# Semaphore thresholds reworked so that no wait starts from zero: the stepped wait helper, expert-weight load and output counter, running expert count, fills counter, and two reuse waits

A Trainium2 kernel in raw Bass, reviewed for correctness before it was run.

## The reference

~~~python
import numpy as np
import jax
import jax.numpy as jnp
def _softmax(x, axis=-1):
    return jax.nn.softmax(x, axis=axis)
def _gelu(x):
    return jax.nn.gelu(x, approximate=True)
def _silu(x):
    return jax.nn.silu(x)
def _sigmoid(x):
    return jax.nn.sigmoid(x)
def _layernorm(x, axis=-1, eps=1e-05):
    m = jnp.mean(x, axis=axis, keepdims=True)
    v = jnp.var(x, axis=axis, keepdims=True)
    return (x - m) / jnp.sqrt(v + eps)
def _scatter_add(tgt, idx, src, axis=0):
    return tgt.at[idx].add(src)
def _segment_sum(src, seg, n):
    return jax.ops.segment_sum(src, seg, n)
kernel_name = 'mk_perceiver_d1_seqx_r4_9be328'
def setup_inputs(seed: int=0):
    np.random.seed(seed)
    _w = jnp.asarray
    def _rec_inputs():
        import jax
        import jax.numpy as jnp
        _rk = jax.random.key(seed)
        x = 7.22e-05 + 1 * jax.random.normal(jax.random.fold_in(_rk, 1), (16, 64, 256), jnp.float32)
        _lenS = 64 - jax.random.randint(jax.random.fold_in(_rk, 7), (16,), 0, max(1, 64 // 4) + 1, jnp.int32)
        _lenS2 = 1601 - jax.random.randint(jax.random.fold_in(_rk, 8), (16,), 0, max(1, 1601 // 4) + 1, jnp.int32)
        _ctx_1024P = jax.random.normal(jax.random.fold_in(_rk, 11), (16, 16, 256), jnp.float32)
        _ctx_1024c = jax.random.dirichlet(jax.random.fold_in(_rk, 511), 0.3 * jnp.ones((16,), jnp.float32), (16, 1601))
        _ctx_1024t = jnp.einsum('bsk,bkd->bsd', _ctx_1024c, _ctx_1024P)
        _ctx_1024t = _ctx_1024t * jax.lax.rsqrt(jnp.mean(jnp.square(_ctx_1024t)) + 1e-12) * 0.953939
        ctx_1024 = 4.13588e-05 + 0.999923 * (_ctx_1024t + 0.3 * jax.random.normal(jax.random.fold_in(_rk, 611), (16, 1601, 256), jnp.float32))
        return (x, ctx_1024)
    x, ctx_1024 = _rec_inputs()
    def _L0_xattn_setup():
        import jax, jax.numpy as jnp
        import numpy as np
        D_MODEL = 256
        H = 16
        D_K = D_MODEL // H
        key = jax.random.key(seed)
        ks = jax.random.split(key, 11)
        B, S = (4, 512)
        scale = 1.0 / np.sqrt(D_MODEL)
        return {'Q': jax.random.normal(ks[0], (B, S, D_MODEL), jnp.float32), 'K': jax.random.normal(ks[1], (B, S, D_MODEL), jnp.float32), 'V': jax.random.normal(ks[2], (B, S, D_MODEL), jnp.float32), 'Wq': jax.random.normal(ks[3], (D_MODEL, D_MODEL), jnp.float32) * scale, 'bq': jnp.zeros((D_MODEL,), jnp.float32), 'Wk': jax.random.normal(ks[4], (D_MODEL, D_MODEL), jnp.float32) * scale, 'bk': jnp.zeros((D_MODEL,), jnp.float32), 'Wv': jax.random.normal(ks[5], (D_MODEL, D_MODEL), jnp.float32) * scale, 'bv': jnp.zeros((D_MODEL,), jnp.float32), 'Wo': jax.random.normal(ks[6], (D_MODEL, D_MODEL), jnp.float32) * scale, 'bo': jnp.zeros((D_MODEL,), jnp.float32)}
    _L0_xattn_all = _L0_xattn_setup()
    _L0_xattn_in = {k: v for k, v in _L0_xattn_all.items() if k in ('Wq', 'bq', 'Wk', 'bk', 'Wv', 'bv', 'Wo', 'bo')}
    del _L0_xattn_all
    def _L0_attn_setup():
        import jax, jax.numpy as jnp
        import numpy as np
        import math
        DIM = 256
        N_HEADS = 16
        HEAD_DIM = DIM // N_HEADS
        def get_sin_cos(seq_len, dim):
            theta = 10000.0 ** (-jnp.arange(0, dim, 2, dtype=jnp.float32) / dim)
            position = jnp.arange(seq_len, dtype=jnp.float32)
            freqs = position[:, None] * theta[None, :]
            emb = jnp.concatenate([jnp.sin(freqs), jnp.cos(freqs)], axis=-1)
            sin = emb[None, None]
            cos = emb[None, None]
            return (sin, cos)
        def rotate_half(x):
            x1, x2 = (x[..., ::2], x[..., 1::2])
            return jnp.concatenate([-x2, x1], axis=-1)
        def apply_rope(q, k):
            sin, cos = get_sin_cos(q.shape[2], q.shape[-1])
            q = q * cos + rotate_half(q) * sin
            k = k * cos + rotate_half(k) * sin
            return (q, k)
        key = jax.random.key(seed)
        ks = jax.random.split(key, 3)
        B, L, D = (2, 512, DIM)
        x = jax.random.normal(ks[0], (B, L, D), dtype=jnp.float32)
        Wqkv = jax.random.normal(ks[1], (D, 3 * D), dtype=jnp.float32) * (1.0 / math.sqrt(D))
        bqkv = jnp.zeros((3 * D,), dtype=jnp.float32)
        Wout = jax.random.normal(ks[2], (D, D), dtype=jnp.float32) * (1.0 / math.sqrt(D))
        bout = jnp.zeros((D,), dtype=jnp.float32)
        return {'x': x, 'Wqkv': Wqkv, 'bqkv': bqkv, 'Wout': Wout, 'bout': bout}
    _L0_attn_all = _L0_attn_setup()
    _L0_attn_in = {k: v for k, v in _L0_attn_all.items() if k in ('Wqkv', 'bqkv', 'Wout', 'bout')}
    del _L0_attn_all
    def _L0_ffn_setup():
        import jax, jax.numpy as jnp
        import numpy as np
        H = 256
        E = 8
        B, S = (4, 512)
        key = jax.random.key(seed)
        k1, k2, k3, k4 = jax.random.split(key, 4)
        x = jax.random.normal(k1, (B, S, H), dtype=jnp.float32)
        wg = jax.random.normal(k2, (H, E), dtype=jnp.float32) * 0.02
        W = jax.random.normal(k3, (E, H, H), dtype=jnp.float32) * 0.02
        b = jax.random.normal(k4, (E, H), dtype=jnp.float32) * 0.02
        return {'x': x, 'wg': wg, 'W': W, 'b': b}
    _L0_ffn_all = _L0_ffn_setup()
    _L0_ffn_in = {k: v for k, v in _L0_ffn_all.items() if k in ('wg', 'W', 'b')}
    del _L0_ffn_all
    return {'x': x, 'ctx_1024': ctx_1024, 'L0_xattn_Wq': _L0_xattn_in['Wq'], 'L0_xattn_bq': _L0_xattn_in['bq'], 'L0_xattn_Wk': _L0_xattn_in['Wk'], 'L0_xattn_bk': _L0_xattn_in['bk'], 'L0_xattn_Wv': _L0_xattn_in['Wv'], 'L0_xattn_bv': _L0_xattn_in['bv'], 'L0_xattn_Wo': _L0_xattn_in['Wo'], 'L0_xattn_bo': _L0_xattn_in['bo'], 'L0_attn_Wqkv': _L0_attn_in['Wqkv'], 'L0_attn_bqkv': _L0_attn_in['bqkv'], 'L0_attn_Wout': _L0_attn_in['Wout'], 'L0_attn_bout': _L0_attn_in['bout'], 'L0_ffn_wg': _L0_ffn_in['wg'], 'L0_ffn_W': _L0_ffn_in['W'], 'L0_ffn_b': _L0_ffn_in['b']}
def reference(x, ctx_1024, L0_xattn_Wq, L0_xattn_bq, L0_xattn_Wk, L0_xattn_bk, L0_xattn_Wv, L0_xattn_bv, L0_xattn_Wo, L0_xattn_bo, L0_attn_Wqkv, L0_attn_bqkv, L0_attn_Wout, L0_attn_bout, L0_ffn_wg, L0_ffn_W, L0_ffn_b):
    import jax
    import jax.numpy as jnp
    def _L0_xattn_ref(Q, K, V, Wq, bq, Wk, bk, Wv, bv, Wo, bo):
        import jax, jax.numpy as jnp
        import numpy as np
        D_MODEL = 256
        H = 16
        D_K = D_MODEL // H
        B, S, _ = Q.shape
        def proj(x, W, b):
            return (x @ W.T + b).reshape(B, -1, H, D_K).transpose(0, 2, 1, 3)
        q = proj(Q, Wq, bq)
        k = proj(K, Wk, bk)
        v = proj(V, Wv, bv)
        scores = jnp.einsum('bhqd,bhkd->bhqk', q, k) / jnp.sqrt(jnp.float32(D_K))
        attn = jax.nn.softmax(scores, axis=-1)
        ctx = jnp.einsum('bhqk,bhkd->bhqd', attn, v)
        ctx = ctx.transpose(0, 2, 1, 3).reshape(B, S, H * D_K)
        return ctx @ Wo.T + bo
    def _L0_attn_ref(x, Wqkv, bqkv, Wout, bout):
        import jax, jax.numpy as jnp
        import numpy as np
        import math
        DIM = 256
        N_HEADS = 16
        HEAD_DIM = DIM // N_HEADS
        def get_sin_cos(seq_len, dim):
            theta = 10000.0 ** (-jnp.arange(0, dim, 2, dtype=jnp.float32) / dim)
            position = jnp.arange(seq_len, dtype=jnp.float32)
            freqs = position[:, None] * theta[None, :]
            emb = jnp.concatenate([jnp.sin(freqs), jnp.cos(freqs)], axis=-1)
            sin = emb[None, None]
            cos = emb[None, None]
            return (sin, cos)
        def rotate_half(x):
            x1, x2 = (x[..., ::2], x[..., 1::2])
            return jnp.concatenate([-x2, x1], axis=-1)
        def apply_rope(q, k):
            sin, cos = get_sin_cos(q.shape[2], q.shape[-1])
            q = q * cos + rotate_half(q) * sin
            k = k * cos + rotate_half(k) * sin
            return (q, k)
        B, L, D = x.shape
        H, Hd = (N_HEADS, HEAD_DIM)
        qkv = (x @ Wqkv + bqkv).reshape(B, L, 3, H, Hd)
        q, k, v = (qkv[:, :, 0], qkv[:, :, 1], qkv[:, :, 2])
        q = q.transpose(0, 2, 1, 3)
        k = k.transpose(0, 2, 1, 3)
        v = v.transpose(0, 2, 1, 3)
        q, k = apply_rope(q, k)
        scores = jnp.einsum('bhqd,bhkd->bhqk', q, k) / math.sqrt(Hd)
        probs = jax.nn.softmax(scores, axis=-1)
        out = jnp.einsum('bhqk,bhkd->bhqd', probs, v)
        out = out.transpose(0, 2, 1, 3).reshape(B, L, D)
        return out @ Wout + bout
    def _L0_ffn_ref(x, wg, W, b):
        import jax, jax.numpy as jnp
        import numpy as np
        H = 256
        E = 8
        B, S = (4, 512)
        Bb, Ss, Hh = x.shape
        Ee = wg.shape[1]
        T = Bb * Ss
        C = T // Ee
        xt = x.reshape(T, Hh)
        logits = xt @ wg
        probs = jax.nn.softmax(logits, axis=-1)
        idx = jnp.argmax(probs, axis=-1)
        mask = jax.nn.one_hot(idx, Ee, dtype=xt.dtype)
        locations = jnp.cumsum(mask, axis=0) - mask
        mask = mask * (locations < C).astype(xt.dtype)
        gate = jnp.sum(probs * mask, axis=-1)
        loc_s = jnp.sum(locations * mask, axis=-1).astype(jnp.int32)
        loc_oh = jax.nn.one_hot(loc_s, C, dtype=xt.dtype)
        dispatch = mask[:, :, None] * loc_oh[:, None, :]
        combine = gate[:, None, None] * dispatch
        exp_in = jnp.einsum('tec,th->ech', dispatch, xt)
        exp_out = jnp.einsum('ech,efh->ecf', exp_in, W) + b[:, None, :]
        out = jnp.einsum('tec,ecf->tf', combine, exp_out)
        return out.reshape(Bb, Ss, Hh)
    x = x + _L0_xattn_ref(_layernorm(x, axis=-1), ctx_1024, ctx_1024, L0_xattn_Wq, L0_xattn_bq, L0_xattn_Wk, L0_xattn_bk, L0_xattn_Wv, L0_xattn_bv, L0_xattn_Wo, L0_xattn_bo)
    x = x + _L0_attn_ref(_layernorm(x, axis=-1), L0_attn_Wqkv, L0_attn_bqkv, L0_attn_Wout, L0_attn_bout)
    x = x + _L0_ffn_ref(_layernorm(x, axis=-1), L0_ffn_wg, L0_ffn_W, L0_ffn_b)
    return x
_drawn_inputs = setup_inputs
def setup_inputs(seed=0):
    import zlib
    import numpy as np
    out = dict(_drawn_inputs(seed))
    spreads = {'L0_xattn_bq': (0.0, 0.332),
     'L0_xattn_bk': (0.0, 0.8),
     'L0_xattn_bv': (0.0, 0.1),
     'L0_xattn_bo': (0.0, 0.1),
     'L0_attn_bqkv': (0.0, 0.1),
     'L0_attn_bout': (0.0, 0.1)}
    factors = {'L0_ffn_b': 8.0}
    for name, (base, spread) in spreads.items():
        noise = np.random.default_rng([zlib.crc32(name.encode()), seed]).standard_normal(out[name].shape)
        drawn = base * np.exp(spread * noise) if base else spread * noise
        out[name] = jnp.asarray(drawn.astype(out[name].dtype))
    for name, factor in factors.items():
        out[name] = (out[name] * factor).astype(out[name].dtype)
    return out
~~~

## The kernel before

This version passed the check below.

Parts that the change does not touch are left out, as marked.

~~~python
import numpy as np
import concourse.bass as bass
from concourse import mybir
from contextlib import ExitStack
P = 128
D = 256
KT = D // P
HEADS = 16
DH = D // HEADS
B = 16
SQ = 64
SK = 1601
NCH = -(-SK // P)
SKP = SK + SK % 2
LAST = SK - (NCH - 1) * P
HP = HEADS // 2
TILES = B * SQ // P
E = 8
CAP = B * SQ // E
EPS = 1e-5
VW = 66
OW = 65
NPAR = 4
NSB = 3
C_ID, C_TRI, C_MASK, C_J, C_DESC, C_ROPE = 0, 128, 256, 264, 266, 274
NCONST = C_ROPE + 2 * DH
NPIECE = -(-SK // 512)
KUNITS = KT * NPIECE
VUNITS = -(-NCH // 2)
MUNITS = HP * NPIECE
NF = KUNITS + VUNITS + MUNITS + 2
F_V, F_M, F_S = KUNITS, KUNITS + VUNITS, KUNITS + VUNITS + MUNITS
SLOTS = [list(range(2 * k, 2 * k + 2)) for k in range(4)]
_m = F_M
for _k in range(4, NCH):
    _take = 3 if _k < 8 else 4
    SLOTS.append(([F_V + _k - 4] if _k - 4 < VUNITS else []) + list(range(_m, _m + _take)))
    _m += _take
SLOTS[-1] += [F_S, F_S + 1]
GPS_CHUNKS = [7, 8, 9, 10, 11, 12]
DVE_CHUNKS = [k for k in range(NCH) if k not in GPS_CHUNKS]
def piece(n):
    return n * 512, min(512, SK - n * 512)
def keys_of(k):
    return k * P, (P if k < NCH - 1 else LAST)
ONES2 = float(np.array([0x3F803F80], np.uint32).view(np.float32)[0])
class Step:
    def __init__(self, i, u):
        self.i, self.u, self.par = i, u, u % 2
        self.front = i is not None or u < B
        self.attend = i is not None or 1 <= u <= B
        self.tail = i is not None or u >= 2
    def at(self, n, c):
        return n * self.u + c if self.i is None else self.i * (2 * n) + (n * self.u + c)
    def half(self, c):
        return self.u // 2 + c if self.i is None else self.i + (self.u // 2 + c)
def wait(eng, sem, step, n, c):
    if step.i is None and n * step.u + c <= 0:
        return
    assert n * step.u + c >= 0
    eng.wait_ge(sem, step.at(n, c))
def run_steps(eng, emit, upto, last):
    emit(Step(None, 0))
    emit(Step(None, 1))
    with eng.Fori(0, (upto - 2) // 2) as i:
        emit(Step(i, 2))
        emit(Step(i, 3))
    for u in range(upto, last):
        emit(Step(None, u))
def last_use(k, slots_now, slots_before):
    for j in range(k - 1, -1, -1):
        if slots_now[j] == slots_now[k]:
            return j
    n = len(slots_before)
    for j in range(n - 1, -1, -1):
        if slots_before[j] == slots_now[k]:
            return j - n
    raise ValueError(k)
POS = {f: n for n, f in enumerate(f for slot in SLOTS for f in slot)}
F_BANK = [n % 2 for n in range(NF)]
V_READ = POS[F_M - 1] + 1
S_BANK = [h % NSB for h in range(2 * NCH)]
P_SLOT = [[(k + par) % NPAR for k in range(NCH)] for par in range(2)]
F_PREV = [last_use(f, F_BANK, F_BANK) for f in range(NF)]
S_PREV = [last_use(h, S_BANK, S_BANK) for h in range(2 * NCH)]
P_PREV = [[last_use(k, P_SLOT[par], P_SLOT[1 - par]) for k in range(NCH)] for par in range(2)]
def build(nc, x, ctxT, wqT, wkT, wvT, bqk, woT, wqkv, wout, brows, wg, weT, be, consts, out):
    f32, bf16 = mybir.dt.float32, mybir.dt.bfloat16
    ALU, ACT, AX = mybir.AluOpType, mybir.ActivationFunctionType, mybir.AxisListType
    ctx = ExitStack()
    with ctx:
        def sb(name, shape, dt=f32):
            return ctx.enter_context(nc.sbuf_tensor(name, shape, dt))
        def sem(name):
            return ctx.enter_context(nc.semaphore(name))
# ... lines 96 to 100 left out
        ones_f = sb("ones_f", [P, P])
        half_neg = sb("half_neg", [P, TILES])
        x_all = sb("x_all", [P, TILES * D])
        att_all = sb("att_all", [P, TILES * D])
        cbuf = [sb(f"cbuf{p}", [P, KT, SK]) for p in range(2)]
        clow = [sb(f"clow{p}", [P, KT, SK], bf16) for p in range(2)]
# ... lines 107 to 136 left out
        q_dram = [nc.dram_tensor(f"q_parts{n}", [B, P, KT, P], bf16, kind="Internal").ap() for n in range(2)]
        st0 = sb("st0", [P, TILES, 6])
        mv0 = sb("mv0", [P, TILES, 2])
        ve0 = sb("ve0", [P, TILES])
        rs0 = sb("rs0", [P, TILES])
        wo_sb = sb("wo_sb", [P, KT, D])
        wqkv_sb = sb("wqkv_sb", [P, KT, 3 * D])
# ... lines 144 to 153 left out
        h1, att2 = room[:, 5120:5376], room[:, 5376:5632]
        att_b, xb = room[:, 5632:5888], room[:, 5888:6144]
        room1 = kstack[1][:, :, :].rearrange("p a n -> p (a n)").bitcast(f32)
        x1, x2, x2b, h2, y = (room1[:, n * D:(n + 1) * D] for n in range(5))
# ... lines 158 to 161 left out
        stats, mv, ve, rs = sb("stats", [P, 2, 6]), sb("mv", [P, 2, 2]), sb("ve", [P, 2]), sb("rs", [P, 2])
        lg, ex, eq, mask, keep, wgt, cum = (sb(n, [P, E]) for n in ("lg", "ex", "eq", "mask", "keep", "wgt", "cum"))
        one1 = sb("one1", [P, 6])
        wT = sb("wT", [E, P])
        ps_front = ctx.enter_context(nc.psum_tensor("ps_front", [P, 2, 512], f32))
        ps_score = ctx.enter_context(nc.psum_tensor("ps_score", [P, NSB, 512], f32))
        ps_out = ctx.enter_context(nc.psum_tensor("ps_out", [P, 2, 512], f32))
        ps_tile = ctx.enter_context(nc.psum_tensor("ps_tile", [P, 512], f32))
        ld_x, ld_c, ld_w, ld_wq, ld_b, ld_t, ld_e = (
            sem(n) for n in ("ld_x", "ld_c", "ld_w", "ld_wq", "ld_b", "ld_t", "ld_e"))
        ones_set, chain0, ve0_rdy, rs0_rdy = (sem(n) for n in ("ones_set", "chain0", "ve0_rdy", "rs0_rdy"))
        fills_set = sem("fills_set")
        h0_rdy, h0T_ps, h0T_rdy, q_ps, q_rdy, qbd_rdy, q_sent, w_rdy = (
            sem(n) for n in ("h0_rdy", "h0T_ps", "h0T_rdy", "q_ps", "q_rdy", "qbd_rdy", "q_sent", "w_rdy"))
# ... lines 176 to 182 left out
        plow_dve, plow_gps = sem("plow_dve"), sem("plow_gps")
        out_copied, out_summed, att_done = sem("out_copied"), sem("out_summed"), sem("att_done")
        ev = {n: sem("t_" + n) for n in (
            "att_b", "attT_ps", "attT", "o_ps", "xb", "x1", "st1", "ag1", "ve1", "rs1",
            "h1", "h1T_ps", "h1T", "qk_ps", "qk", "v_ps", "v", "rotA", "rotB", "rot",
            "rT_ps", "rT", "kbd", "s_ps0", "s_ps1", "smax0", "smax1", "sub0", "sub1", "sexp",
            "ssum", "srec", "pT_ps0", "pT_ps1", "pT0", "pT1", "pv_ps", "att2", "att2T_ps", "att2T",
            "w_ps", "x1b", "x2", "st2", "ag2", "ve2", "rs2", "h2", "h2T_ps", "h2T",
            "lg_ps", "lg", "lmax", "lneg", "eqd", "eqm", "mask", "ex", "gate", "loc_ps",
            "keep", "cum", "wgt", "wT_ps", "wT", "b_ps", "y0", "y", "out",
            "e_ps0", "e_ps1", "e_ps2", "e_ps3")}
        y_step = sem("t_y_step")
# ... lines 195 to 200 left out
        def _(sp):
            sp.dma_start(x_all[:, :].rearrange("p (t d) -> p t d", t=TILES),
                         x.rearrange("(t p) d -> p t d", p=P)).then_inc(ld_x, 16)
            sp.dma_start(wq_sb, wqT.rearrange("(k p) n -> p k n", p=P)).then_inc(ld_wq, 16)
            sp.dma_start(cbuf[0][:, :, :], ctxT[0].rearrange("(k p) n -> p k n", p=P)).then_inc(c_loaded[0], 16)
            def steps(step):
                par = step.par
                now, nxt = step.at(1, 0), step.at(1, 2)
                wait(sp, score_done, step, 2 * NCH, -2 * NCH)
                sp.wait_ge(q_sent, 32)
                for g, n in enumerate((0, 0, 1)):
                    src = q_dram[n][bass.ds(now, 1)] if step.i is not None else q_dram[n][step.u:step.u + 1]
                    for r in range(4):
                        sp.dma_start(qstack[par][32 * g:32 * g + 32, :, :]
                                     .rearrange("p (t r) c -> p r t c", r=4)[:, r],
                                     src[0, 32 * r:32 * r + 32]).then_inc(q_loaded, 16)
                for t in range(KT):
                    wait(sp, front_free, step, NF, NPIECE * (t + 1))
                    for g, src in enumerate((khigh, klow, khigh)):
                        for r in range(4):
                            sp.dma_start(kstack[par][32 * g:32 * g + 32, 4 * t + r, 0:SK],
                                         src[32 * r:32 * r + 32, t, :]).then_inc(k_stacked[t], 16)
                if step.i is not None or step.u + 2 < B:
                    wait(sp, front_done, step, NF, V_READ)
                    src = ctxT[nxt] if step.i is None else ctxT[bass.ds(nxt, 1)][0]
                    sp.dma_start(cbuf[par][:, :, :], src.rearrange("(k p) n -> p k n", p=P))\
                        .then_inc(c_loaded[par], 16)
            sp.wait_ge(q_ps, 4)
            sp.dma_start(cbuf[1][:, :, :], ctxT[1].rearrange("(k p) n -> p k n", p=P)).then_inc(c_loaded[1], 16)
            sp.wait_ge(qbd_rdy, 4)
            sp.dma_start(q_dram[0].rearrange("b p t c -> p b t c"), qbd_hi).then_inc(q_sent, 16)
            sp.dma_start(q_dram[1].rearrange("b p t c -> p b t c"), qbd_lo).then_inc(q_sent, 16)
            sp.wait_ge(q_sent, 32)
            run_steps(sp, steps, B - 2, B)
            sp.wait_ge(front_done, NF * (B - 1) + V_READ)
            for k in range(KT):
                sp.dma_start(we_sb[k].rearrange("p (e n) -> p e n", e=E),
                             weT.rearrange("e (k p) n -> k p e n", p=P)[k]).then_inc(ld_e, 16)
            with sp.Fori(0, TILES) as tile:
                row = sp.snap(tile * P)
                sp.wait_ge(ev["y"], tile + 1)
                sp.wait_ge(ld_x, 16)
                sp.dma_start(out[bass.ds(row, P), :], y[:, :]).then_inc(ev["out"], 16)
            sp.wait_ge(ev["out"], 16 * TILES)
        @block.gpsimd
        def _(pool):
            nc.gpsimd.memset(ones_f[:, :], 1.0).then_inc(ones_set, 1)
            nc.gpsimd.memset(half_neg[:, :], -0.5).then_inc(ones_set, 1)
            pool.dma_start(cst[:, :], consts).then_inc(ld_c, 16)
            pool.dma_start(w_f[0][:, :, :], wkT.rearrange("(k p) n -> p k n", p=P)).then_inc(ld_w, 16)
            pool.dma_start(w_f[1][:, :, :], wvT.rearrange("(k p) n -> p k n", p=P)).then_inc(ld_w, 16)
            pool.dma_start(bcol[:, :, :], bqk).then_inc(ld_b, 16)
            pool.dma_start(wo_sb[:, :, :], woT.rearrange("(k p) n -> p k n", p=P)).then_inc(ld_t, 16)
            pool.dma_start(wqkv_sb[:, :, :], wqkv.rearrange("(k p) n -> p k n", p=P)).then_inc(ld_t, 16)
            pool.dma_start(wout_sb[:, :, :], wout.rearrange("(k p) n -> p k n", p=P)).then_inc(ld_t, 16)
            pool.dma_start(wg_sb[:, :, :], wg.rearrange("(k p) n -> p k n", p=P)).then_inc(ld_t, 16)
            pool.dma_start(be_sb[:, :], be).then_inc(ld_t, 16)
            pool.dma_start(brow[:, :, :].rearrange("p a n -> p (a n)"), brows.partition_broadcast(P)).then_inc(ld_t, 16)
            pool.wait_ge(ones_set, 2)
            pool.wait_ge(ve0_rdy, 1)
            nc.gpsimd.tensor_tensor(rs0[:, :], ve0[:, :], half_neg[:, :], ALU.pow).then_inc(rs0_rdy, 1)
            def low_context(step, par):
                for k in range(KT):
                    for a, n in ((0, 801), (801, 800)):
# ... lines 265 to 287 left out
            run_steps(pool, steps, B - 2, B + 2)
            with pool.Fori(0, TILES) as tile:
                for n in range(2):
                    pool.wait_ge(ev[("ve1", "ve2")[n]], tile + 1)
# ... lines 292 to 294 left out
        def _(pe):
            pe.wait_ge(ld_c, 16)
            for t in range(TILES):
                pe.wait_ge(h0_rdy, t + 1)
                if t >= 2:
# ... lines 300 to 304 left out
            pe.wait_ge(ld_wq, 16)
            pe.wait_ge(h0T_rdy, TILES)
            for o in range(KT):
                for half in range(2):
                    for k, hT in enumerate((h0T, h0T2)):
                        mm = nc.tensor.matmul(ps_score[:, half, :] if o == 0 else ps_out[:, half, :],
                                              wq_sb[:, k, o * P:(o + 1) * P], hT[:, half * 512:half * 512 + 512],
                                              start=(k == 0), stop=(k == KT - 1))
                    mm.then_inc(q_ps, 1)
            pe.wait_ge(w_rdy, 4)
            def front_unit(step, f):
# ... lines 316 to 318 left out
                if f < F_V:
# ... lines 320 to 322 left out
                    for j, (w, c, k) in enumerate(terms):
                        rhs = clow[par][:, k, n0:n0 + nn] if c else c_high(par, k, n0, nn)
                        mm = nc.tensor.matmul(bank[:, 0:nn], w[0][:, k, t * P:(t + 1) * P], rhs,
                                              start=(j == 0), stop=(j == len(terms) - 1))
                elif f < F_M:
                    for a, c in enumerate(range(2 * (f - F_V), min(2 * (f - F_V) + 2, NCH))):
                        n0, nn = keys_of(c)
                        terms = [(w, hi, k) for k in range(KT) for w, hi in ((w_hi, 1), (w_lo, 1), (w_hi, 0))]
                        for j, (w, hi, k) in enumerate(terms):
                            lhs = c_high(par, k, n0, nn) if hi else clow[par][:, k, n0:n0 + nn]
                            mm = nc.tensor.matmul(bank[0:nn, a * D:(a + 1) * D], lhs, w[1][:, k, :],
                                                  start=(j == 0), stop=(j == len(terms) - 1))
                elif f < F_S:
# ... lines 336 to 340 left out
                    mm = nc.tensor.matmul(bank[:, 0:nn], qstack[par][0:96, hp, :], kstack[par][0:96, hp, n0:n0 + nn],
                                          start=True, stop=True)
                else:
                    wait(pe, shift_ready, step, 1, 1)
                    for j in range(4):
# ... lines 346 to 360 left out
            def weigh(step, k, back):
# ... lines 362 to 364 left out
                if k in GPS_CHUNKS:
                    wait(pe, plow_gps, step, len(GPS_CHUNKS), GPS_CHUNKS.index(k) + 1 - back * len(GPS_CHUNKS))
                else:
                    wait(pe, plow_dve, step, len(DVE_CHUNKS), DVE_CHUNKS.index(k) + 1 - back * len(DVE_CHUNKS))
                if k == 0:
                    wait(pe, out_copied, step, 1, -back)
                for hp in range(HP):
                    o = ps_out[:, hp // 4, (hp % 4) * OW:(hp % 4 + 1) * OW]
                    for part in range(2):
                        lhs = plow[slot][0:nn, hp * P:(hp + 1) * P] if part else p_high(slot, hp * P, P)[0:nn]
                        mm = nc.tensor.matmul(o, lhs, vstack[b][0:nn, k, hp, 0:OW],
                                              start=(k == 0 and part == 0 and hp % 4 == 0),
                                              stop=(k == NCH - 1 and part == 1 and hp % 4 == 3),
                                              skip_group_check=True)
                mm.then_inc(pv_done, 1)
            def steps(step):
                for k in range(NCH):
                    if k >= 2 and step.attend:
                        weigh(step, k - 2, 1)
                    if k < 2 and step.tail:
                        weigh(step, NCH - 2 + k, 2)
                    if step.attend:
                        if k == 0:
                            if step.i is None and step.u == 1:
                                pe.wait_ge(fills_set, 7)
                            wait(pe, front_free, step, NF, 0)
                        score_half(step, 2 * k)
                        score_half(step, 2 * k + 1)
                    if step.front:
                        if k == 0:
                            pe.wait_ge(c_loaded[step.par], step.half(1) * 16)
                            wait(pe, clow_done, step, 4, 4)
                        for f in SLOTS[k]:
                            front_unit(step, f)
            run_steps(pe, steps, B, B + 2)
            def transposes(src, n, need, free, done, tile):
                pe.wait_ge(ev[need], tile + 1)
                if free is not None:
                    pe.wait_ge(ev[free[0]], tile + free[1])
                for j in range(n):
                    mm = nc.tensor.transpose(ps_tile[:, j * P:(j + 1) * P], src[:, j * P:(j + 1) * P], ident)
                mm.then_inc(ev[done], 1)
            def product(lhsT, rhs, n, need, free, done, tile):
                pe.wait_ge(ev[need], tile + 1)
                if free is not None:
                    pe.wait_ge(ev[free], tile + 1)
                for k in range(KT):
                    mm = nc.tensor.matmul(ps_tile[:, 0:n], lhsT[:, k, :], rhs(k), start=(k == 0), stop=(k == KT - 1))
                mm.then_inc(ev[done], 1)
            pe.wait_ge(ld_t, 16 * 6)
            pe.wait_ge(ld_e, 16 * KT)
            pe.wait_ge(ones_set, 2)
            with pe.Fori(0, TILES) as tile:
                transposes(att_b, 2, "att_b", ("y", 0), "attT_ps", tile)
                product(attT, lambda k: wo_sb[:, k, :], D, "attT", None, "o_ps", tile)
                transposes(h1, 2, "h1", None, "h1T_ps", tile)
                product(h1T, lambda k: wqkv_sb[:, k, 0:2 * D], 2 * D, "h1T", None, "qk_ps", tile)
                product(h1T, lambda k: wqkv_sb[:, k, 2 * D:3 * D], D, "qk", None, "v_ps", tile)
                transposes(rot, 4, "rot", ("v", 1), "rT_ps", tile)
                for g in range(2):
                    pe.wait_ge(ev["kbd"], tile + 1)
                    if g == 1:
                        pe.wait_ge(ev["sub0"], tile + 1)
                    for b in range(2):
                        mm = nc.tensor.matmul(ps_tile[64 * b:64 * b + 64, :], qkT[:, g, 64 * b:64 * b + 64], kbd[:, g, b, :],
                                              start=True, stop=True)
                    mm.then_inc(ev[f"s_ps{g}"], 1)
                for g in range(2):
                    transposes(sc[:, g, :], 4, "sexp", ("sub1", 1) if g == 0 else ("pT0", 1), f"pT_ps{g}", tile)
                pe.wait_ge(ev["pT1"], tile + 1)
                for hp in range(HP):
                    for b in range(2):
                        mm = nc.tensor.matmul(ps_tile[64 * b:64 * b + 64, hp * 32:(hp + 1) * 32],
                                              pT[:, hp, 64 * b:64 * b + 64],
                                              vbd[b][:, hp, :, :].rearrange("p j d -> p (j d)"), start=True, stop=True)
                mm.then_inc(ev["pv_ps"], 1)
                transposes(att2, 2, "att2", None, "att2T_ps", tile)
                product(att2T, lambda k: wout_sb[:, k, :], D, "att2T", None, "w_ps", tile)
                transposes(h2, 2, "h2", None, "h2T_ps", tile)
                product(h2T, lambda k: wg_sb[:, k, :], E, "h2T", None, "lg_ps", tile)
                pe.wait_ge(ev["mask"], tile + 1)
                pe.wait_ge(ev["cum"], tile)
                nc.tensor.matmul(ps_tile[:, 0:E], tri, mask[:, :], start=True, stop=False)
                nc.tensor.matmul(ps_tile[:, 0:E], ones_f[:, :], cum[:, :], start=False, stop=True).then_inc(ev["loc_ps"], 1)
                pe.wait_ge(ev["wgt"], tile + 1)
                nc.tensor.transpose(ps_tile[0:E, 0:P], wgt[:, :], ident).then_inc(ev["wT_ps"], 1)
                pe.wait_ge(ev["wT"], tile + 1)
                nc.tensor.matmul(ps_tile[:, 0:D], wT[:, :], be_sb[:, :], start=True, stop=True).then_inc(ev["b_ps"], 1)
                for n in range(E // 2):
                    if n == 0:
                        pe.wait_ge(ev["y0"], tile + 1)
                    else:
                        pe.wait_ge(y_step, tile * E + 2 * n)
                    for k in range(KT):
                        mm = nc.tensor.matmul(ps_tile[:, :], h2T[:, k, :], we_sb[k][:, 2 * n * D:2 * (n + 1) * D],
                                              start=(k == 0), stop=(k == KT - 1))
                    mm.then_inc(ev[f"e_ps{n}"], 1)
        @block.scalar
        def _(act):
            for t in range(TILES):
                act.wait_ge(h0T_ps, t + 1)
                for k, hT in enumerate((h0T, h0T2)):
                    cp = nc.scalar.copy(hT[:, t * P:(t + 1) * P], ps_front[:, t % 2, k * P:(k + 1) * P])
                cp.then_inc(h0T_rdy, 1)
            def steps(step):
                par = step.par
                for k in range(NCH):
                    if k == 2 and step.tail:
                        wait(act, pv_done, step, NCH, -NCH)
                        wait(act, att_done, step, 2, -4)
                        nc.scalar.copy(osb2[:, :, :], ps_out[:, :, 0:4 * OW]).then_inc(out_copied, 1)
                    if step.attend:
                        b = 1 - par
                        _, nn = keys_of(k)
                        slot = P_SLOT[b][k]
                        for e in range(2):
                            h = 2 * k + e
                            wait(act, score_done, step, 2 * NCH, h + 1 - 2 * NCH)
                            if e == 0:
                                wait(act, pv_done, step, NCH, P_PREV[b][k] + 1 - NCH)
                            nc.scalar.activation(prob[slot][0:nn, e * 512:e * 512 + 512],
                                                 ps_score[0:nn, S_BANK[h], :], ACT.Exp).then_inc(exp_done, 1)
                    if step.front:
                        for f in SLOTS[k]:
                            if f >= F_M and f < F_S:
                                continue
                            wait(act, front_done, step, NF, POS[f] + 1)
                            bank = ps_front[:, F_BANK[POS[f]], :]
                            if f < F_V:
                                t, n = divmod(f, NPIECE)
                                n0, nn = piece(n)
                                if n == 0:
                                    wait(act, k_stacked[t], step, 192, 0)
                                nc.scalar.activation(khigh[:, t, n0:n0 + nn], bank[:, 0:nn], ACT.Identity,
                                                     bias=bcol[:, 1, t:t + 1]).then_inc(high_done, 1)
                            elif f < F_M:
                                c0 = 2 * (f - F_V)
                                nch = min(2, NCH - c0)
                                rows = P if c0 + nch < NCH else LAST
                                if f == F_V:
                                    wait(act, pv_done, step, NCH, -NCH)
                                nc.scalar.copy(vstack[par][0:rows, c0:c0 + nch, :, 0:32],
                                               bank[0:rows, 0:nch * D].rearrange("p (c h d) -> p c h d", c=nch, h=HP))\
                                    .then_inc(high_done, 1)
                            else:
                                h0_ = 4 * (f - F_S)
                                nc.scalar.copy(qstack[par][96:98, h0_:h0_ + 4, :],
                                               bank[96:98, :].rearrange("p (h c) -> p h c", h=4)).then_inc(front_free, 1)
            run_steps(act, steps, B, B + 2)
            def evacuate(dst, n, need, done, tile):
                act.wait_ge(ev[need], tile + 1)
                nc.scalar.copy(dst, ps_tile[:, 0:n]).then_inc(ev[done], 1)
            flat = lambda a: a[:, :, :].rearrange("p a b -> p (a b)")
            with act.Fori(0, TILES) as tile:
                evacuate(flat(attT), D, "attT_ps", "attT", tile)
                evacuate(flat(h1T), D, "h1T_ps", "h1T", tile)
                evacuate(flat(qkT), 2 * D, "rT_ps", "rT", tile)
                for g in range(2):
                    act.wait_ge(ev[f"sub{g}"], tile + 1)
                    nc.scalar.activation(sc[:, g, :], sc[:, g, :], ACT.Exp).then_inc(ev["sexp"], 1) if g == 1 else \
                        nc.scalar.activation(sc[:, g, :], sc[:, g, :], ACT.Exp)
                for g in range(2):
                    evacuate(flat(pT)[:, g * 512:(g + 1) * 512], 512, f"pT_ps{g}", f"pT{g}", tile)
                evacuate(flat(att2T), D, "att2T_ps", "att2T", tile)
                evacuate(flat(h2T), D, "h2T_ps", "h2T", tile)
                act.wait_ge(ev["lneg"], tile + 1)
                nc.scalar.activation(ex[:, :], lg[:, :], ACT.Exp, bias=one1[:, 1:2], accum_out=one1[:, 2:3])\
                    .then_inc(ev["ex"], 1)
                act.wait_ge(ev["wT_ps"], tile + 1)
                nc.scalar.copy(wT[:, :], ps_tile[0:E, 0:P]).then_inc(ev["wT"], 1)
        @block.vector
        def _(dve):
            count = [0]
            def link(ins):
                count[0] += 1
                ins.then_inc(chain0, 1)
                dve.wait_ge(chain0, count[0])
            nc.vector.memset(kstack[0][96:98, :, :].rearrange("p a n -> p (a n)").bitcast(f32), ONES2).then_inc(fills_set, 1)
            for p in range(2):
                nc.vector.memset(vstack[p][:, :, :, 64:66], 1.0).then_inc(fills_set, 1)
            dve.wait_ge(ld_x, 16)
            for t in range(TILES):
                st = nc.vector.bn_stats(st0[:, t, :], x_all[:, t * D:(t + 1) * D])
            link(st)
            for t in range(TILES):
                ag = nc.vector.bn_aggr(mv0[:, t, :], st0[:, t, :])
            link(ag)
# ... lines 552 to 556 left out
            dve.wait_ge(rs0_rdy, 1)
            for t in range(TILES):
                if t >= 4:
                    dve.wait_ge(h0T_ps, t - 3)
# ... lines 561 to 569 left out
            for o in range(KT):
                for half in range(2):
                    dve.wait_ge(q_ps, 2 * o + half + 1)
                    last = nc.vector.tensor_scalar(
                        qT[o][:, half * 512:half * 512 + 512], ps_score[:, half, :] if o == 0 else ps_out[:, half, :],
                        DH ** -0.5, bq4[:, o:o + 1], ALU.mult, ALU.add)
            link(last)
            for o in range(KT):
                last = nc.vector.tensor_copy(qhi[o][:, :], qT[o][:, :])
            link(last)
            for o in range(KT):
                last = nc.vector.tensor_tensor(qlo[o][:, :], qT[o][:, :], qhi[o][:, :], ALU.subtract)
            link(last)
            for o in range(KT):
                for src, dst in ((qhi[o], qbd_hi), (qlo[o], qbd_lo)):
                    for j in range(2):
                        last = nc.vector.tensor_scalar(dst[:, :, o, j * SQ:(j + 1) * SQ],
                                                       src[:, :].rearrange("p (b q) -> p b q", b=B), jmask[:, j:j + 1], None,
                                                       ALU.mult)
                    last.then_inc(qbd_rdy, 1)
            dve.wait_ge(q_sent, 32)
            nc.vector.memset(kstack[1][96:98, :, :].rearrange("p a n -> p (a n)").bitcast(f32), ONES2).then_inc(fills_set, 1)
            nc.vector.memset(cum[:, :], 0.0).then_inc(fills_set, 1)
            for b in range(2):
                nc.vector.memset(vbd[b][:, :, :, :], 0.0).then_inc(fills_set, 1)
            def low_prob(step, k):
                b = 1 - step.par
                _, nn = keys_of(k)
                slot = P_SLOT[b][k]
                wait(dve, exp_done, step, 2 * NCH, 2 * k + 2 - 2 * NCH)
                wait(dve, pv_done, step, NCH, P_PREV[b][k] + 1 - NCH)
                nc.vector.tensor_tensor(plow[slot][0:nn, :], prob[slot][0:nn, :], p_high(slot, 0, HP * P)[0:nn],
                                        ALU.subtract).then_inc(plow_dve, 1)
            def steps(step):
                par = step.par
                for k in range(NCH):
                    if step.attend and k >= 1 and k - 1 in DVE_CHUNKS:
                        low_prob(step, k - 1)
                    if k == 3 and step.tail:
                        wait(dve, out_copied, step, 1, -1)
                        nc.vector.reciprocal(orec[:, :], osb[:, :, 64])
                        nc.vector.tensor_tensor(osum[:, :, :], osb[:, :, 0:32], osb[:, :, 32:64], ALU.add)\
                            .then_inc(out_summed, 1)
# ... lines 613 to 615 left out
                        for j in range(2):
                            half = slice(64 * j, 64 * j + 64)
                            dst = att_all[rows, bass.ds(col, D)] if step.i is not None else att_all[rows, col:col + D]
                            nc.vector.tensor_tensor(
                                dst.rearrange("p (h j d) -> p h j d", h=HP, j=2)[:, :, j, :],
                                osum[half, :, j * DH:(j + 1) * DH],
                                orec[half, :].unsqueeze(2).to_broadcast([64, HP, DH]), ALU.mult).then_inc(att_done, 1)
                    if step.front:
                        for f in SLOTS[k]:
# ... lines 625 to 637 left out
                            elif f < F_M:
                                c0 = 2 * (f - F_V)
                                nch = min(2, NCH - c0)
                                rows = P if c0 + nch < NCH else LAST
                                v = vstack[par][0:rows, c0:c0 + nch, :, :]
                                nc.vector.tensor_tensor(v[:, :, :, 32:64],
# ... lines 644 to 675 left out
            dve.wait_ge(ld_t, 16 * 6)
            dve.wait_ge(att_done, 2 * B)
            with dve.Fori(0, TILES) as tile:
                col = tile * D
                tt(att_b[:, :], att_all[:, bass.ds(col, D)], brow[:, 0, :], ALU.add, "att_b", tile)
                tt(xb[:, :], x_all[:, bass.ds(col, D)], brow[:, 1, :], ALU.add, "xb", tile)
                tt(x1[:, :], ps_tile[:, 0:D], xb[:, :], ALU.add, "x1", tile, ("o_ps", "xb"))
# ... lines 683 to 729 left out
                dve.wait_ge(ev["lg"], tile + 1)
                nc.vector.reduce_max(one1[:, 0:1], lg[:, :], AX.X).then_inc(ev["lmax"], 1)
                dve.wait_ge(ev["lmax"], tile + 1)
                nc.vector.tensor_scalar_mul(one1[:, 1:2], one1[:, 0:1], -1.0).then_inc(ev["lneg"], 1)
                nc.vector.scalar_tensor_tensor(eq[:, :], lg[:, :], one1[:, 0:1], desc, ALU.is_equal, ALU.mult)\
                    .then_inc(ev["eqd"], 1)
                dve.wait_ge(ev["eqd"], tile + 1)
                nc.vector.reduce_max(one1[:, 3:4], eq[:, :], AX.X).then_inc(ev["eqm"], 1)
                dve.wait_ge(ev["eqm"], tile + 1)
                nc.vector.tensor_scalar(mask[:, :], desc, one1[:, 3:4], None, ALU.is_equal).then_inc(ev["mask"], 1)
                dve.wait_ge(ev["ex"], tile + 1)
                nc.vector.reciprocal(one1[:, 4:5], one1[:, 2:3]).then_inc(ev["gate"], 1)
                dve.wait_ge(ev["loc_ps"], tile + 1)
                dve.wait_ge(ev["mask"], tile + 1)
                nc.vector.scalar_tensor_tensor(keep[:, :], ps_tile[:, 0:E], float(CAP), mask[:, :], ALU.is_lt, ALU.mult)\
                    .then_inc(ev["keep"], 1)
                tt(cum[:, :], cum[:, :], mask[:, :], ALU.add, "cum", tile)
                dve.wait_ge(ev["keep"], tile + 1)
                dve.wait_ge(ev["gate"], tile + 1)
                nc.vector.tensor_scalar(wgt[:, :], keep[:, :], one1[:, 4:5], None, ALU.mult).then_inc(ev["wgt"], 1)
                dve.wait_ge(ev["out"], tile * 16)
                tt(y[:, :], ps_tile[:, 0:D], x2[:, :], ALU.add, "y0", tile, ("b_ps",))
                dve.wait_ge(ev["y0"], tile + 1)
                for n in range(E):
                    if n % 2 == 0:
                        dve.wait_ge(ev[f"e_ps{n // 2}"], tile + 1)
                    if n:
                        dve.wait_ge(y_step, tile * E + n)
                    last = nc.vector.scalar_tensor_tensor(y[:, :], ps_tile[:, (n % 2) * D:(n % 2 + 1) * D], wgt[:, n:n + 1],
                                                          y[:, :], ALU.mult, ALU.add).then_inc(y_step, 1)
                dve.wait_ge(y_step, tile * E + E)
                nc.vector.tensor_copy(one1[:, 5:6], y[:, 0:1]).then_inc(ev["y"], 1)
_INS = ["x", "ctxT", "wqT", "wkT", "wvT", "bqk", "woT", "wqkv", "wout", "brows", "wg", "weT", "be", "consts"]
def shape_constants():
    c = np.zeros((P, NCONST), np.float32)
    p = np.arange(P)
    c[:, C_ID:C_ID + P] = np.eye(P)
    c[:, C_TRI:C_TRI + P] = p[:, None] < p[None, :]
    c[:, C_MASK:C_MASK + 8] = (p[:, None] // DH) == np.arange(8)[None, :]
    c[:, C_J:C_J + 2] = (p[:, None] // DH % 2) == np.arange(2)[None, :]
    c[:, C_DESC:C_DESC + E] = E - np.arange(E)
# ... lines 771 to 776 left out
def kernel(**inputs):
# ... lines 778 to 783 left out
    arrays = {
# ... lines 785 to 789 left out
        "wqkv": a["L0_attn_Wqkv"], "wout": a["L0_attn_Wout"],
        "wg": a["L0_ffn_wg"], "weT": t(a["L0_ffn_W"], 0, 2, 1), "be": a["L0_ffn_b"], "consts": shape_constants(),
        "bqk": t(_np.stack([a["L0_xattn_bq"], a["L0_xattn_bk"]]).reshape(2, KT, P), 2, 0, 1),
        "brows": _np.concatenate([a["L0_xattn_bv"], a["L0_xattn_bo"], a["L0_attn_bqkv"], a["L0_attn_bout"]]),
# ... lines 794 to 796 left out
    for name in _INS:
        v = _np.ascontiguousarray(arrays[name])
        ins[f"in_{name}"] = v
        args.append(nc.dram_tensor(f"in_{name}", v.shape, _mybir.dt.from_np(v.dtype), kind="ExternalInput").ap())
    args.append(nc.dram_tensor("out_0", (B * SQ, D), _mybir.dt.float32, kind="ExternalOutput").ap())
# ... lines 802 to 805 left out
~~~

## The change

The change removes every wait that is trivially true on its first trip, so that each remaining wait names a real earlier event. The helper now asserts a threshold above zero. The running expert count's clearing memset becomes the first increment of `ev["cum"]`, and the second half of the expert weights becomes the first increment of `ev["out"]`, with thresholds raised to match. Two waits that could be for zero are dropped because other waits already imply the same order.

~~~diff
--- before.py
+++ after.py
@@ -56,9 +56,9 @@
         return self.u // 2 + c if self.i is None else self.i + (self.u // 2 + c)
 def wait(eng, sem, step, n, c):
     if step.i is None and n * step.u + c <= 0:
         return
-    assert n * step.u + c >= 0
+    assert n * step.u + c > 0
     eng.wait_ge(sem, step.at(n, c))
 def run_steps(eng, emit, upto, last):
     emit(Step(None, 0))
     emit(Step(None, 1))
@@ -234,15 +234,15 @@
             run_steps(sp, steps, B - 2, B)
             sp.wait_ge(front_done, NF * (B - 1) + V_READ)
             for k in range(KT):
                 sp.dma_start(we_sb[k].rearrange("p (e n) -> p e n", e=E),
-                             weT.rearrange("e (k p) n -> k p e n", p=P)[k]).then_inc(ld_e, 16)
+                             weT.rearrange("e (k p) n -> k p e n", p=P)[k]).then_inc(ev["out"] if k else ld_e, 16)
             with sp.Fori(0, TILES) as tile:
                 row = sp.snap(tile * P)
                 sp.wait_ge(ev["y"], tile + 1)
                 sp.wait_ge(ld_x, 16)
                 sp.dma_start(out[bass.ds(row, P), :], y[:, :]).then_inc(ev["out"], 16)
-            sp.wait_ge(ev["out"], 16 * TILES)
+            sp.wait_ge(ev["out"], 16 * TILES + 16)
         @block.gpsimd
         def _(pool):
             nc.gpsimd.memset(ones_f[:, :], 1.0).then_inc(ones_set, 1)
             nc.gpsimd.memset(half_neg[:, :], -0.5).then_inc(ones_set, 1)
@@ -385,9 +385,9 @@
                         weigh(step, NCH - 2 + k, 2)
                     if step.attend:
                         if k == 0:
                             if step.i is None and step.u == 1:
-                                pe.wait_ge(fills_set, 7)
+                                pe.wait_ge(fills_set, 6)
                             wait(pe, front_free, step, NF, 0)
                         score_half(step, 2 * k)
                         score_half(step, 2 * k + 1)
                     if step.front:
@@ -411,12 +411,13 @@
                 for k in range(KT):
                     mm = nc.tensor.matmul(ps_tile[:, 0:n], lhsT[:, k, :], rhs(k), start=(k == 0), stop=(k == KT - 1))
                 mm.then_inc(ev[done], 1)
             pe.wait_ge(ld_t, 16 * 6)
-            pe.wait_ge(ld_e, 16 * KT)
+            pe.wait_ge(ld_e, 16)
+            pe.wait_ge(ev["out"], 16)
             pe.wait_ge(ones_set, 2)
             with pe.Fori(0, TILES) as tile:
-                transposes(att_b, 2, "att_b", ("y", 0), "attT_ps", tile)
+                transposes(att_b, 2, "att_b", None, "attT_ps", tile)
                 product(attT, lambda k: wo_sb[:, k, :], D, "attT", None, "o_ps", tile)
                 transposes(h1, 2, "h1", None, "h1T_ps", tile)
                 product(h1T, lambda k: wqkv_sb[:, k, 0:2 * D], 2 * D, "h1T", None, "qk_ps", tile)
                 product(h1T, lambda k: wqkv_sb[:, k, 2 * D:3 * D], D, "qk", None, "v_ps", tile)
@@ -442,9 +443,9 @@
                 product(att2T, lambda k: wout_sb[:, k, :], D, "att2T", None, "w_ps", tile)
                 transposes(h2, 2, "h2", None, "h2T_ps", tile)
                 product(h2T, lambda k: wg_sb[:, k, :], E, "h2T", None, "lg_ps", tile)
                 pe.wait_ge(ev["mask"], tile + 1)
-                pe.wait_ge(ev["cum"], tile)
+                pe.wait_ge(ev["cum"], tile + 1)
                 nc.tensor.matmul(ps_tile[:, 0:E], tri, mask[:, :], start=True, stop=False)
                 nc.tensor.matmul(ps_tile[:, 0:E], ones_f[:, :], cum[:, :], start=False, stop=True).then_inc(ev["loc_ps"], 1)
                 pe.wait_ge(ev["wgt"], tile + 1)
                 nc.tensor.transpose(ps_tile[0:E, 0:P], wgt[:, :], ident).then_inc(ev["wT_ps"], 1)
@@ -470,9 +471,8 @@
                 par = step.par
                 for k in range(NCH):
                     if k == 2 and step.tail:
                         wait(act, pv_done, step, NCH, -NCH)
-                        wait(act, att_done, step, 2, -4)
                         nc.scalar.copy(osb2[:, :, :], ps_out[:, :, 0:4 * OW]).then_inc(out_copied, 1)
                     if step.attend:
                         b = 1 - par
                         _, nn = keys_of(k)
@@ -588,9 +588,9 @@
                                                        ALU.mult)
                     last.then_inc(qbd_rdy, 1)
             dve.wait_ge(q_sent, 32)
             nc.vector.memset(kstack[1][96:98, :, :].rearrange("p a n -> p (a n)").bitcast(f32), ONES2).then_inc(fills_set, 1)
-            nc.vector.memset(cum[:, :], 0.0).then_inc(fills_set, 1)
+            nc.vector.memset(cum[:, :], 0.0).then_inc(ev["cum"], 1)
             for b in range(2):
                 nc.vector.memset(vbd[b][:, :, :, :], 0.0).then_inc(fills_set, 1)
             def low_prob(step, k):
                 b = 1 - step.par
@@ -746,9 +746,9 @@
                 tt(cum[:, :], cum[:, :], mask[:, :], ALU.add, "cum", tile)
                 dve.wait_ge(ev["keep"], tile + 1)
                 dve.wait_ge(ev["gate"], tile + 1)
                 nc.vector.tensor_scalar(wgt[:, :], keep[:, :], one1[:, 4:5], None, ALU.mult).then_inc(ev["wgt"], 1)
-                dve.wait_ge(ev["out"], tile * 16)
+                dve.wait_ge(ev["out"], tile * 16 + 16)
                 tt(y[:, :], ps_tile[:, 0:D], x2[:, :], ALU.add, "y0", tile, ("b_ps",))
                 dve.wait_ge(ev["y0"], tile + 1)
                 for n in range(E):
                     if n % 2 == 0:
~~~

## The check

The check is the build for the chip, then a run in the instruction-level simulator with its race detector on. The run must end, and the outputs must be finite and agree with the reference within bounds. The ways it can end:

A. it passes
B. a data race: two accesses to the same memory (SBUF, PSUM or DRAM) that nothing orders, a PSUM bank conflict among them
C. a semaphore race: a wait that different increments can meet, or an increment or clear that is not ordered with a wait and can change what the wait sees
D. deadlock or hang: instructions wait on each other for ever, whether the build finds the cycle, the simulator stops, or the run times out
E. NaN or inf turns up in an output or on the way
F. wrong values: finite, but they differ from the reference by more than the check allows
G. a read of memory that was never written or still holds another tile's data, or an access out of bounds
H. the build refuses the kernel: no space, an operand or instruction that the hardware rules do not allow, or a check of the builder such as low-precision accumulation
I. the chip stops the program with an error

## The review, before the run

Constants used below: B = 16, TILES = 8, NCH = 13, KT = 2, E = 8.

**Dropped `wait(act, att_done, step, 2, -4)`.** This is the riskiest edit. ACT overwrites the `osb2` staging at step u, k = 2. DVE read `osb` at step u-1, k = 3 (`reciprocal`, then the add into `osum`).
- The remaining wait is `wait(act, pv_done, step, NCH, -NCH)`, that is 13(u-1), so every chunk of context u-2 has been weighed.
- PE weighs chunk 3 of that context only after `plow_dve` reaches 7(u-2)+4.
- DVE raises that count in `low_prob(step, 3)`, emitted at k = 4 of step u-1, after the k = 3 tail in DVE program order.
- The chain is DVE reads, `plow_dve`, PE, `pv_done`, ACT write. Chunk 3 is in `DVE_CHUNKS` (0 to 6).
- The last tail, u = 17, follows step 16, which still attends, so the chain holds there. The first tail, u = 2, has no predecessor.
- `orec` and `osum` are rewritten by DVE after `out_copied`, so the same chain covers the previous step's products.
- The chain needs a later DVE completion to cover earlier DVE instructions. The version that passed already relies on that: `link(st)` follows eight `bn_stats` and only the last one signals.

**Dropped `("y", 0)` on the first transpose of a tile.** It protected `ps_tile` against the previous tile's final `scalar_tensor_tensor` reads. PE still waits `att_b` at tile+1. DVE produces `att_b` only after `dve.wait_ge(y_step, tile * E + E)` of the previous tile, so all eight reads are complete. ACT's last read of `ps_tile`, the `wT` copy, is already waited for by PE.

**`ev["out"]` with two kinds of increment.** The load of `we_sb[1]` adds 16 and each output DMA adds 16.
- PE waits 16 before its tile loop. DVE waits 16(tile+1) before writing `y`. SP finally waits 16·8+16 = 144, which equals the total.
- Output DMA 0 needs `ev["y"]` at 1, which follows PE's and DVE's waits for the weight load, so it cannot supply part of that first 16.
- Output DMA t needs `y` of tile t, and DVE waits for DMA t-1 before starting that `y`. At most one DMA is in flight on the semaphore, so no partial counts mix.
- `ld_e` now gets 16 from k = 0 only, and PE waits 16. Both halves are therefore covered before any expert matmul.
- SP issues the loads without waiting on the tile loop, so no cycle appears.

**`ev["cum"]`.** The memset gives 1 and each tile's add gives 1. At tile t PE waits t+1, meaning the memset plus t earlier adds. The add of tile t comes after `loc_ps` of tile t, so the wait does not need it. All increments come from DVE in order. DVE's own read of `cum` follows `loc_ps`, hence PE's wait.

**`fills_set`.** Before: `kstack[0]` 1, `vstack` 2, `kstack[1]` 1, `cum` 1, `vbd` 2, total 7. Now it is 6, and PE waits 6. Only PE needs these fills from another engine, and no other waiter is visible.

**Assertion `> 0`.** In the loop u is 2 or 3, so zero arises only where c = -2n. The visible waits at u = 2 all stay positive:
- `score_done` gives 26 and `pv_done` gives 13.
- `out_copied` gives 1.
- The back-2 `plow_gps` waits give 5 and 6.
- `P_PREV` waits go back at most four slots and stay positive.

The only visible zero was the removed `att_done` wait. Straight-line steps still return early at or below zero. A wait in an omitted section with c = -2n would stop the build.

**Unchanged.** Shapes, dtypes, PSUM layout (2+3+2+1 = 8 banks), matmul start flags and arithmetic are untouched. `cum` is still cleared before its first read.

Least trusted place: the `osb` reuse, which now rests on the long chain through `plow_dve` and `pv_done`. It closes for every step.

Chances: A 0.92, B 0.025, C 0.02, D 0.015, E 0.002, F 0.005, G 0.003, H 0.008, I 0.002.

Forecast: A

## The result

The version passed the check.

## An earlier try

An earlier version of this change failed with a data race:

~~~text
RaceCondition: Single-core race (core 0)
READ(kstack1) without proper synchronization with prior op WRITE(kstack1) that updates t_out to 16, but this READ only waited on t_out >= 0. The prior op is SDMA packets on HWDGE queue of SP (qSPDynamicHW) engines 0 (#598 on engine 0).
Prior Instruction I-387 :  SP DMACopy out=[dt.float32@kstack1_set+1024:[[6408, 1], [1, 256]]] in=[dt.float32@in_brows_set:[[256, 1], [1, 256]]] queue=qSPDynamicHW mode=Copy oob_is_err=True cce_op=AluOpType.bypass single_packet=False ant_dge_precooked=True  update:S[t_out]+=16
Current Instruction I-3101 :  PE Matmult out=[dt.float32@ps_score_set+128:[[1536, 128], [1, 128]]] in=[dt.bfloat16@qstack1_set+128:[[1024, 98], [1, 128]], dt.bfloat16@kstack1_set+1986:[[12816, 98], [1, 128]]] start_tensor_calc=True stop_tensor_calc=True tile_size=(128, 128) tile_position=(0, 0) 
~~~

From that version to this one:

~~~diff
--- before.py
+++ after.py
@@ -229,20 +229,19 @@
             sp.dma_start(cbuf[1][:, :, :], ctxT[1].rearrange("(k p) n -> p k n", p=P)).then_inc(c_loaded[1], 16)
             sp.wait_ge(qbd_rdy, 4)
             sp.dma_start(q_dram[0].rearrange("b p t c -> p b t c"), qbd_hi).then_inc(q_sent, 16)
             sp.dma_start(q_dram[1].rearrange("b p t c -> p b t c"), qbd_lo).then_inc(q_sent, 16)
             sp.wait_ge(q_sent, 32)
             run_steps(sp, steps, B - 2, B)
             sp.wait_ge(front_done, NF * (B - 1) + V_READ)
             for k in range(KT):
                 sp.dma_start(we_sb[k].rearrange("p (e n) -> p e n", e=E),
-                             weT.rearrange("e (k p) n -> k p e n", p=P)[k]).then_inc(ld_e, 16)
-            sp.dma_start(y[0:1, 0:D], brows[0:D].unsqueeze(0)).then_inc(ev["out"], 16)
+                             weT.rearrange("e (k p) n -> k p e n", p=P)[k]).then_inc(ev["out"] if k else ld_e, 16)
             with sp.Fori(0, TILES) as tile:
                 row = sp.snap(tile * P)
                 sp.wait_ge(ev["y"], tile + 1)
                 sp.wait_ge(ld_x, 16)
                 sp.dma_start(out[bass.ds(row, P), :], y[:, :]).then_inc(ev["out"], 16)
             sp.wait_ge(ev["out"], 16 * TILES + 16)
         @block.gpsimd
         def _(pool):
             nc.gpsimd.memset(ones_f[:, :], 1.0).then_inc(ones_set, 1)
@@ -407,19 +406,20 @@
                 mm.then_inc(ev[done], 1)
             def product(lhsT, rhs, n, need, free, done, tile):
                 pe.wait_ge(ev[need], tile + 1)
                 if free is not None:
                     pe.wait_ge(ev[free], tile + 1)
                 for k in range(KT):
                     mm = nc.tensor.matmul(ps_tile[:, 0:n], lhsT[:, k, :], rhs(k), start=(k == 0), stop=(k == KT - 1))
                 mm.then_inc(ev[done], 1)
             pe.wait_ge(ld_t, 16 * 6)
-            pe.wait_ge(ld_e, 16 * KT)
+            pe.wait_ge(ld_e, 16)
+            pe.wait_ge(ev["out"], 16)
             pe.wait_ge(ones_set, 2)
             with pe.Fori(0, TILES) as tile:
                 transposes(att_b, 2, "att_b", None, "attT_ps", tile)
                 product(attT, lambda k: wo_sb[:, k, :], D, "attT", None, "o_ps", tile)
                 transposes(h1, 2, "h1", None, "h1T_ps", tile)
                 product(h1T, lambda k: wqkv_sb[:, k, 0:2 * D], 2 * D, "h1T", None, "qk_ps", tile)
                 product(h1T, lambda k: wqkv_sb[:, k, 2 * D:3 * D], D, "qk", None, "v_ps", tile)
                 transposes(rot, 4, "rot", ("v", 1), "rT_ps", tile)
                 for g in range(2):
~~~

## Which parts matter

Each of these was run through the same check:

- the change without its part at lines 238 to 244 (from `weT.rearrange("e (k p) n -> k p e n", p=P)[k]).then_inc(ld_e, 16)`) of the kernel before: deadlocked ("DeadlockException: Deadlock detected! / simulate(): machine quiescent with 19 timeline(s) still parked — deadlock: /   core 0 I-3388: parked on SemWait { wait: SyncWait { sync_type: semaphore, id: 207, ant_name: Some("t_out"), wait_mode: sem_ge_imm, wait_value: Some(16), wait_reg: None }, receive_overhead_ns: 12 }")
- the change without its part at lines 415 to 446 (from `pe.wait_ge(ld_e, 16 * KT)`) of the kernel before: deadlocked ("DeadlockException: Deadlock detected! / simulate(): machine quiescent with 19 timeline(s) still parked — deadlock: /   core 0 I-3387: parked on SemWait { wait: SyncWait { sync_type: semaphore, id: 106, ant_name: Some("ld_e"), wait_mode: sem_ge_imm, wait_value: Some(32), wait_reg: None }, receive_overhead_ns: 12 }")
- the change without its part at lines 592 to 750 (from `nc.vector.memset(cum[:, :], 0.0).then_inc(fills_set, 1)`) of the kernel before: deadlocked ("DeadlockException: Deadlock detected! / simulate(): machine quiescent with 30 timeline(s) still parked — deadlock: /   core 0 I-3467: parked on DeviceAcquire { device: Engine { engine: PE, component: WAIT_STAGE }, role: OTHER, parts: DeviceParts { mask: 65535, mode: 0 } }")

## Why

**`ev["out"]` counts.** The counter gets 16 from the load of `we_sb[1]` and 16 from each of the 8 output DMAs, 144 in all. That equals `sp.wait_ge(ev["out"], 16 * TILES + 16)`.

DVE waits for `tile * 16 + 16` before it writes `y`, which is the load plus every earlier output DMA. PE waits for 16 before its tile loop, and an output DMA needs `ev["y"]`, which needs that loop. No two DMAs are therefore in flight on this semaphore at once, and the first 16 can come only from the load.

Two runs with a part left out bear on this.
- **SP part left out.** PE's wait on `ev["out"]` stands before its tile loop. The only increments left are the output DMAs in SP's loop, behind `sp.wait_ge(ev["y"], tile + 1)`. PE waits for SP, SP for `y` from DVE, and DVE for PE's products. The run deadlocked on `t_out` at 16.
- **PE part left out.** `pe.wait_ge(ld_e, 16 * KT)` asks for 32 before the tile loop, while SP's changed load code gives `ld_e` only 16. The run deadlocked on `ld_e` at 32.

**The earlier try.** It fed the counter from a new DMA into `y[0:1, 0:D]`. `y` is the fifth slice of `room1`, which is `kstack[1]`, so the write starts at float 1024, or bf16 2048, as the message's `kstack1_set+1024` shows.

The reported matmul reads bf16 1986 to 2113 of `kstack1` on 98 partitions, and the two ranges overlap. SP's last wait before that DMA was for `front_done` up to the value units of context 15. The scores of context 15 are issued in PE's step 16, after that point, and nothing held the write back for them. The passing version adds no writer: it moves the increment onto a load that the kernel already issued at that place.

**`ev["cum"]`.** The memset gives 1 and each tile's add gives 1. At tile t PE waits for t+1, the memset and t adds. DVE's next add comes after its wait on `loc_ps`, so it cannot overwrite `cum` under PE's read.

With the DVE part left out, PE's wait for 1 at tile 0 stands before the matmul that raises `loc_ps`. DVE's first add stands after its wait for `loc_ps`. PE waits for DVE and DVE for PE. The run deadlocked with an instruction parked at PE's wait stage; that this wait is the cause is read from the code.

Moving the memset's increment but leaving PE at `tile` would have left that wait one add short; the previous tile's add would then have been covered only through other waits, such as `ev["mask"]`, which DVE raises after that add in program order (not run).

**`fills_set`.** One, two, one and two memsets give 6, the number PE waits for. A wait left at 7 would never be met (not run).

**Dropped `att_done` wait.** ACT's copy into `osb2` at step u follows `pv_done` at 13(u-1). PE reaches that count only after weighing chunk 3 of context u-2, which needs `plow_dve` at 7(u-2)+4. DVE raises that at k = 4 of step u-1, after its reads of `osb` at k = 3. Had chunk 3 and every later chunk been in `GPS_CHUNKS`, this path would not exist (not run).

**Dropped `("y", 0)`.** `att_b` of a tile follows `dve.wait_ge(y_step, tile * E + E)` of the tile before, which covers DVE's last reads of `ps_tile`.

**Not settled.** No run isolates the two dropped waits, the `fills_set` pair or the stricter assertion. The passing run covers them only together. PE's own wait on `ev["out"]` may be redundant, since expert matmuls also wait for `y0`; dropping it alone was not run.

## On a chip

No run on a chip is shown. The `osb2` order rests on a later DVE completion covering earlier DVE reads; that is read from the code, and the simulator's pass does not measure it on hardware. Mixing two DMA sources on `ev["out"]` rests on never having two in flight: the Trainium skill's page "DMA: Bandwidth & Descriptors" warns that when two DMAs in flight share a semaphore, a wait for the earlier one can pass before its data has landed, because the later one's early engine completions fill the count.

## The review in hindsight

The review forecast A and was right. The step that decided the shared counter was "At most one DMA is in flight on the semaphore, so no partial counts mix", reached by placing each output DMA behind DVE's wait for the one before. It also noted that output DMA 0 cannot supply the first 16, and that is the dependency which closed into a deadlock when the SP part was left out.

For the dropped `att_done` wait it did not stop at saying that another wait implied the order. It worked the chain through `plow_dve`, PE and `pv_done` with counts, and checked the first tail (u = 2) and the last (u = 17).

Its totals for `ld_e` and `ev["cum"]` are consistent with the two other part-left-out runs. It named the `osb` reuse as the least trusted place; no run isolates that part, so only the whole pass speaks for it. Its reservation about the assertion in sections left out was sound, and the successful build closed it.

## What to carry to other kernels

When a semaphore's starting value is supplied by a new first increment, shift every wait on it and check who can issue that increment before the first waiter; the three runs that left one engine's part unchanged all deadlocked. Take the increment from an operation that already exists and is already ordered. A dummy write added only for its increment has its own destination, and if that buffer shares storage with a live one, as `y` does with `kstack[1]`, it is a race unless waits order it against the accesses to that one. Where a wait asks for part of what several DMAs add to one semaphore, check that other waits keep the DMAs it does not count from being in flight together with those it counts.
